# A change to a kernel

A Trainium2 kernel in raw Bass. Each change is traced through the code before it is run; then its result is given, and at the end why.

## The inputs

From the reference program:

~~~python
kernel_name = 'mk_lm_tower_d1_tok_ids1024_r4_0212c5'
~~~

The reference program's inputs, by name, type and shape:

~~~text
x: int32 [64, 128]
L0_tok_level_emb: float32 [32, 256]
L0_attn_Wq: float32 [256, 256]
L0_attn_Wkv: float32 [512, 256]
L0_attn_Wproj: float32 [256, 256]
L0_attn_bproj: float32 [256]
L0_ffn_gate_w: float32 [8, 256]
L0_ffn_gate_b: float32 [8]
L0_ffn_expert_w: float32 [8, 256, 256]
L0_ffn_expert_b: float32 [8, 256]
~~~

## The kernel

This version passes the check below. Parts that the changes do not touch are left out, as marked.

~~~python
from contextlib import ExitStack
import concourse.bass as bass
from concourse import mybir
F32, F32R, BF16 = mybir.dt.float32, mybir.dt.float32r, mybir.dt.bfloat16
I8, I16, I32 = mybir.dt.int8, mybir.dt.int16, mybir.dt.int32
ALU = mybir.AluOpType
ACT = mybir.ActivationFunctionType
AX = mybir.AxisListType
B, N, C = 64, 128, 256
L, H, D = 32, 16, 16
E, K = 8, 2
SCALE_EMB, EPS = 0.15, 1e-5
OPEN, CLOSE = (40, 91, 123), (41, 93, 125)
QF = 16.0
KC = C // 128
H4 = H // 4
YT = E // 2
GB = 8
NG = B // GB
GS = 32
NT = NG * GS // 128
QG = NG // NT
S = NG * GS
NPASS = GB * L // GS
Y_PARTS = YT + 1
ROUNDS = GB // 2
FAR = 4096.0
def layer_kernel(nc, x, emb, wqT, wkT, wvT, wpT, bproj, gwT, gb, ew, eb, out, lev_dram):
    ctx = ExitStack()
    with ctx:
        def sb(name, shape, dt=F32):
            return ctx.enter_context(nc.sbuf_tensor(name, shape, dt))
        def sem(name):
            return ctx.enter_context(nc.semaphore(name))
# ... lines 35 to 44 left out
        ones = sb("ones", [128, 128], BF16)
        below = [sb(f"below_{i}", [B, B], BF16) for i in range(2)]
        upto = [sb(f"upto_{i}", [B, B], BF16) for i in range(2)]
        ident = sb("ident", [128, 128], BF16)
# ... lines 49 to 68 left out
        ews = sb("ews", [128, YT, KC, 2 * C])
        ewh, ewl = sb("ewh", [128, 2, KC, 2 * C], F32R), sb("ewl", [128, 2, KC, 2 * C], F32R)
# ... lines 71 to 131 left out
        xT = sb("xT", [128, NT, KC, 128])
# ... lines 133 to 145 left out
        gate_x = sb("gate_x", [128, NT, E])
# ... lines 147 to 149 left out
        acc = sb("acc", [128, NT, 2, C])
# ... lines 151 to 154 left out
        ps = ctx.enter_context(nc.psum_tensor("ps", [128, 8, 512], F32))
        bank = [ps[:, i, :] for i in range(8)]
# ... lines 157 to 174 left out
        ps_lg = [bank[3 + 2 * t][:, 0:E] for t in range(NT)]
        ps_gT = [bank[4 + t][0:96, 128:256] for t in range(NT)]
        ps_bias = [bank[4 + t][:, 256:512] for t in range(NT)]
        Y_BANK = (6, 6), (2, 2), (7, 7), (6, 2), (7, 7), (1, 1), (6, 6), (7, 1)
        Y_READ = (0, 0), (0, 0), (0, 0), (2, 4), (6, 6), (0, 0), (7, 7), (10, 12)
        X_BANK = (0, 3, 4, 2), (1, 5, 6, 7)
        tok_in, emb_in, emb4_in, bp_in = sem("tok_in"), sem("emb_in"), sem("emb4_in"), sem("bp_in")
        w_in = {n: sem(f"w{n}_in") for n in "kqvp"}
        gw_in, gb_in, eb_in = sem("gw_in"), sem("gb_in"), sem("eb_in")
        ew_in = [sem(f"ew_in{n}") for n in range(YT)]
        lev_out, stored = sem("lev_out"), sem("stored")
        levB_in = [sem(f"levB_in{t}") for t in range(NT)]
        part_ready, col_ready, mhalf_ready = sem("part_ready"), sem("col_ready"), sem("mhalf_ready")
# ... lines 188 to 191 left out
        embs_ready, hb_ready, ext1_ready = sem("embs_ready"), sem("hb_ready"), sem("ext1_ready")
        lower_ready, sid_ready, hi_ready, mean_ready, parts_ready = (
            sem("lower_ready"), sem("sid_ready"), sem("hi_ready"), sem("mean_ready"), sem("parts_ready"))
        ewl_ready, xl_ready = sem("ewl_ready"), sem("xl_ready")
        pad_ready, eb3_ready, gate3_ready = sem("pad_ready"), sem("eb3_ready"), sem("gate3_ready")
# ... lines 197 to 206 left out
        zh8_ready, zh_ready, joined = sem("zh8_ready"), sem("zh_ready"), sem("joined")
        high_ready, low_ready = sem("high_ready"), sem("low_ready")
# ... lines 209 to 225 left out
        ewh_ready, xh_ready = sem("ewh_ready"), sem("xh_ready")
# ... lines 227 to 236 left out
        def by_act(n):
            return n % 4 < (3, 4, 4, 4)[n // 4] if n < QG * ROUNDS else n % 2 == 0
        def x_bank(t, r, i):
            return bank[X_BANK[t * (1 - r % 2)][i]]
        def rounds_before(t, r):
            n = ROUNDS * t + r
            return n if t == 0 else n - 1
        WARM = 1, 2, 1, 1
        MOVES = NT * ROUNDS * QG
        ACT_MOVES = sum(by_act(n) for n in range(MOVES))
        DVE_MOVES = MOVES - ACT_MOVES
        def act_moved(n):
            return sum(by_act(m) for m in range(n))
        def first_batch(n):
            t, r, i = n // (QG * ROUNDS), n // QG % ROUNDS, n % QG
            return GB * (QG * t + i) + 2 * r
        block = ctx.enter_context(nc.Block())
        @block.sync
        def _(sp):
            sp.dma_start(tok[:, :], x).then_inc(tok_in, 16)
            sp.dma_start(w_f["k"][:, :, :], wkT).then_inc(w_in["k"], 16)
            sp.dma_start(emb4[:, :], emb.rearrange("(a l) c -> a l c", a=1).broadcast_to([4, L, C])).then_inc(emb4_in, 16)
            sp.dma_start(w_f["v"][:, :, :], wvT).then_inc(w_in["v"], 16)
            sp.dma_start(bp[:, :], bproj.rearrange("(a c) -> a c", a=1).broadcast_to([128, C])).then_inc(bp_in, 16)
            sp.dma_start(w_f["p"][:, :, :], wpT).then_inc(w_in["p"], 16)
            sp.dma_start(gw[:, :, :], gwT).then_inc(gw_in, 16)
            sp.dma_start(gbB[:, :], gb.rearrange("(a e) -> a e", a=1).broadcast_to([128, E])).then_inc(gb_in, 16)
            for n in range(2):
                sp.dma_start(ews[:, n, :, :], ew[:, n]).then_inc(ew_in[n], 16)
            sp.wait_ge(pad_ready, 1)
            for part in range(3):
                sp.dma_start(ebs[32 * part:32 * part + E, :], eb).then_inc(eb_in, 16)
            sp.wait_ge(sid_ready, 1)
            sp.dma_start(lev_dram, sid[:, :]).then_inc(lev_out, 16)
            for n in range(2, YT):
                sp.dma_start(ews[:, n, :, :], ew[:, n]).then_inc(ew_in[n], 16)
            sp.wait_ge(lev_out, 16)
            for t in range(NT):
                for a in range(QG):
                    g = QG * t + a
                    sp.dma_start(levB[32 * a:32 * a + 32, t, :],
                                 lev_dram[GB * g:GB * (g + 1), :].rearrange("(a j) n -> a (j n)", a=1)
                                 .broadcast_to([32, GB * N])).then_inc(levB_in[t], 16)
            for n in range(MOVES):
                if by_act(n):
                    sp.wait_ge(act_staged, act_moved(n + 1))
                else:
                    sp.wait_ge(dve_staged, n + 1 - act_moved(n))
                b0 = first_batch(n)
                sp.dma_start(out[b0:b0 + 2].rearrange("b (p h) c -> (b p) (h c)", h=2),
                             stage[:, b0:b0 + 2, :].rearrange("p b c -> p (b c)")).then_inc(stored, 16)
            sp.wait_ge(deep_ready, 1)
            more = sp.value_load(deep[0:1, 0:1], min_val=0, max_val=B)
            with sp.If(more > 0):
                sp.wait_ge(dve_staged, DVE_MOVES + (NPASS - 1) * MOVES)
                for g in range(B // 4):
                    for b0 in (4 * g, 4 * g + 2):
                        sp.dma_start(out[b0:b0 + 2].rearrange("b (p h) c -> (b p) (h c)", h=2),
                                     stage[:, b0:b0 + 2, :].rearrange("p b c -> p (b c)")).then_inc(stored, 16)
                sp.wait_ge(stored, 16 * (MOVES + B // 2))
            sp.wait_ge(stored, 16 * MOVES)
        @block.gpsimd
        def _(pool):
            p = nc.gpsimd
            p.iota(part_i[:, :], pattern=[[0, 1]], base=0, channel_multiplier=1).then_inc(part_ready, 1)
            p.iota(col[:, :], pattern=[[1, 128]], base=0, channel_multiplier=0,
                   allow_small_or_imprecise_dtypes=True).then_inc(col_ready, 1)
            p.memset(ones[:, :], 1.0).then_inc(ones_ready, 1)
            p.memset(scan_in[:, :, 1], float(L - 1)).then_inc(scan_const, 1)
            p.memset(zeros[:, :], 0.0).then_inc(scan_const, 1)
# ... lines 307 to 310 left out
            p.iota(gcol[:, :, :], pattern=[[-GB * int(FAR), NG], [1, GS]], base=0, channel_multiplier=int(FAR),
                   allow_small_or_imprecise_dtypes=True).then_inc(gcol_ready, 1)
            p.iota(lev_table[:, :, :, :], pattern=[[0, 1], [1, L], [0, 16]], base=0, channel_multiplier=0,
                   allow_small_or_imprecise_dtypes=True).then_inc(table_ready, 1)
            pool.wait_ge(mhalf_ready, 1)
            pool.wait_ge(ve1_ready, 1)
# ... lines 317 to 326 left out
            p.iota(scol[:, :, :], pattern=[[0, NG], [1, GS]], base=0, channel_multiplier=0,
                   allow_small_or_imprecise_dtypes=True).then_inc(scol_ready, 1)
            p.affine_select(lower[:, :, :], ones[:, 0:E * E].rearrange("p (e f) -> p e f", e=E), pattern=[[1, E], [-1, E]],
                            compare_op=ALU.is_ge, fill=0.0, base=-1, channel_multiplier=0).then_inc(lower_ready, 1)
# ... lines 331 to 338 left out
            def projection_mean():
                pool.wait_ge(wb_ready["p"], KC)
                p.tensor_scalar(wp_mean[:, :], wp_sum[:, :], -1 / C, None, ALU.mult).then_inc(mean_ready, 1)
                pool.wait_ge(mean_ready, 1)
                p.tensor_scalar(mean_parts[:, 0, :], wp_mean[:, :], 1.0, None, ALU.mult).then_inc(hi_ready, 1)
                pool.wait_ge(hi_ready, 1)
                p.tensor_tensor(mean_parts[:, 1, :], wp_mean[:, :], mean_parts[:, 0, :], ALU.subtract)\
                    .then_inc(parts_ready, 1)
            def low_biases():
                pool.wait_ge(eb_high, 1)
                pool.wait_ge(zh_ready, 1)
                pool.wait_ge(ext1_ready, 2)
                p.tensor_tensor(eb3[32:64, :], ebs[32:64, :], eb3[32:64, :].bitcast(F32), ALU.subtract).then_inc(eb3_ready, 1)
                pool.wait_ge(eb3_ready, 1)
            def one_block(blk):
                pool.wait_ge(ex_ready, NT * (blk + 1))
                pool.wait_ge(cnt2_ready, blk + 1)
                for half in range(2):
                    if half == 0:
                        pool.wait_ge(ext_ready, blk + 1)
                    else:
                        if isinstance(blk, int):
                            projection_mean()
                            pool.wait_ge(v_ready, 1)
                        pool.wait_ge(pc_ready, 2 * NT * blk + 2)
                    hs = slice(half * H // 2, (half + 1) * H // 2)
                    p.tensor_tensor(ext[:, 1, hs], ex[:, 1, hs], cnt2[:, 1:2, :].broadcast_to([128, H // 2, L]), ALU.mult)\
                        .then_inc(ext1_ready, 1)
                first = isinstance(blk, int)
                if first:
                    low_biases()
                def deviation(t):
                    pool.wait_ge(ve2_ready, NT * blk + t + 1)
                    p.tensor_tensor(rs2[:, t:t + 1], ve2[:, t:t + 1], mhalf[:, :], ALU.pow).then_inc(rs2_ready, 1)
                def low_gates(t):
                    pool.wait_ge(gate_high, NT * blk + t + 1)
                    p.tensor_tensor(gate3[:, t, 2, 0:E], gate[:, t], gate3[:, t, 0, 0:E].bitcast(F32), ALU.subtract)\
                        .then_inc(gate3_ready, 1)
                def low_weights(n, k):
                    pool.wait_ge(ewh_ready, KC * (n - 2) + k + 1)
                    for half in range(2):
                        at = slice(half * C, (half + 1) * C)
                        p.tensor_tensor(ewl[:, n - 2, k, at], ews[:, n, k, at], ewh[:, n - 2, k, at].bitcast(F32),
                                        ALU.subtract).then_inc(ewl_ready, 1)
                deviation(0)
                low_gates(0)
                if first:
                    low_weights(2, 0)
                    low_weights(2, 1)
                    low_weights(3, 0)
                pool.wait_ge(xh_ready, KC * (blk + 1))
                p.tensor_tensor(xl[:, :, :], xT[:, 1], xh[:, :, :].bitcast(F32), ALU.subtract).then_inc(xl_ready, 1)
                deviation(1)
                if first:
                    low_weights(3, 1)
                low_gates(1)
            one_block(0)
            pool.wait_ge(deep_ready, 1)
            more = pool.value_load(deep[0:1, 0:1], min_val=0, max_val=B)
            with pool.If(more > 0):
                with pool.Fori(1, NPASS) as blk:
# ... lines 400 to 403 left out
        def _(act):
# ... lines 405 to 407 left out
            def to_int8(n):
                act.wait_ge(w_in[n], 16)
                a.activation(w_8[n][:, :, :], w_f[n][:, :, :], ACT.Copy, scale=QF).then_inc(w8_ready[n], 1)
            def to_bf16(n):
                act.wait_ge(w8_ready[n], 1)
                a.activation(w_b[n][:, :, :], w_8[n][:, :, :], ACT.Copy, scale=1 / QF).then_inc(wb_ready[n], 1)
            to_int8("k")
            to_bf16("k")
            act.wait_ge(xq8_ready, 1)
            a.activation(xq[:, :], xq8[:, :], ACT.Copy, scale=1 / QF).then_inc(xq_ready, 1)
            to_int8("q")
            to_bf16("q")
            act.wait_ge(k_ps, 1)
            a.activation(k8[:, :, :], ps_k, ACT.Copy, scale=QF).then_inc(k8_ready, 1)
            act.wait_ge(k8_ready, 1)
            a.activation(kb[:, :, :], k8[:, :, :], ACT.Copy, scale=1 / QF).then_inc(kb_ready, 1)
            act.wait_ge(q_ps, 1)
            a.activation(q8[:, :, :], ps_q, ACT.Copy, scale=QF).then_inc(q8_ready, 1)
            act.wait_ge(q8_ready, 1)
            a.activation(qb[:, :, :], q8[:, :, :], ACT.Copy, scale=1 / QF).then_inc(qb_ready, 1)
            to_int8("v")
            act.wait_ge(s_ps, 1)
            a.activation(s8[:, :, :].rearrange("p (a h) l -> p a (h l)", a=2), ps_s, ACT.Copy, scale=D ** -0.5 * QF).then_inc(s8_ready, 1)
            act.wait_ge(s8_ready, 1)
            a.activation(sb16[:, :, :], s8[:, :, :], ACT.Copy).then_inc(s16_ready, 1)
            to_bf16("v")
            act.wait_ge(hb_ready, 1)
            a.activation(hb_copy[:, :], hb[:, :], ACT.Copy, scale=-1 / C, accum_out=hb_mean[:, :]).then_inc(hb_mean_ready, 1)
            def one_block(blk):
                first = isinstance(blk, int)
# ... lines 438 to 444 left out
                if first:
                    act.wait_ge(v_ps, 1)
                    a.activation(v8[:, :], ps_v, ACT.Copy, scale=QF).then_inc(v8_ready, 1)
                    to_int8("p")
                    act.wait_ge(w8_ready["p"], 1)
# ... lines 450 to 452 left out
                def heads_down(t, halves):
                    for half in halves:
                        act.wait_ge(pT_ps, 2 * (NT * blk + t) + half + 1)
                        a.activation(pcT[:, t, 2 * half:2 * half + 2], ps_pT[half], ACT.Copy).then_inc(pcT_ready, 1)
                def values(t):
                    act.wait_ge(z_ps, KC * (NT * blk + t) + (1, KC)[t])
                    if t == 0:
                        a.activation(z8[:, t, 0], ps_z[t][0], ACT.Copy).then_inc(z8_ready, 1)
                        act.wait_ge(z8_ready, NT * blk + 1)
                        a.activation(zq[:, t, 0], z8[:, t, 0], ACT.Copy, scale=1 / QF).then_inc(zq_ready, 1)
                    else:
                        a.activation(z8[:, t], ps_z1, ACT.Copy).then_inc(z8_ready, 1)
                        act.wait_ge(z8_ready, NT * blk + NT)
                        a.activation(zq[:, t], z8[:, t], ACT.Copy, scale=1 / QF).then_inc(zq_ready, 1)
                def high_weights(n, k):
                    a.activation(ewh[:, n - 2, k], ews[:, n, k], ACT.Copy).then_inc(ewh_ready, 1)
                def transposed(t):
                    for k in range(KC):
                        act.wait_ge(xT_ps, KC * (NT * blk + t) + k + 1)
                        a.activation(xT[:, t, k], ps_xT[t][k], ACT.Copy).then_inc(xT_ready, 1)
                def transposed_high():
                    act.wait_ge(xT_ready, KC * NT * (blk + 1))
                    for k in range(KC):
                        a.activation(xh[:, k], xT[:, 1, k], ACT.Copy).then_inc(xh_ready, 1)
                def residual(t):
                    act.wait_ge(st2_ready, NT * blk + t + 1)
                    a.activation(h1[:, t], ps_h[t], ACT.Copy).then_inc(h1_ready, 1)
                def gate_parts(t):
                    act.wait_ge(gate_ready, 2 * (NT * blk + t + 1))
                    a.activation(gate3[:, t, 0:2, 0:E], gate[:, t:t + 1].broadcast_to([128, 2, E]), ACT.Copy)\
                        .then_inc(gate_high, 1)
                def gates(t):
                    act.wait_ge(gT_ps, NT * blk + t + 1)
                    a.activation(gateT[:, t], ps_gT[t], ACT.Copy).then_inc(gateT_ready, 1)
                def exponentials(t):
                    act.wait_ge(top_ready, NT * blk + t + 1)
                    a.activation(exg[:, t], lgm[:, t], ACT.Exp).then_inc(exg_ready, 1)
                def picks(t):
                    if first:
                        act.wait_ge(levB_in[t], 16 * QG)
                    a.activation(apart[:, :], levB[:, t, :], ACT.Abs, bias=lev_n[:, :]).then_inc(apart_ready, 1)
                    act.wait_ge(apart_ready, NT * blk + t + 1)
                    a.activation((pick0, pick)[t][:, :, :].rearrange("p j n -> p (j n)"), apart[:, :], ACT.Relu, bias=1.0,
                                 scale=-1.0).then_inc(pick_ready, 1)
                def move(t, r, groups=range(QG)):
                    for i in groups:
                        n = QG * (ROUNDS * t + r) + i
                        if by_act(n):
                            act.wait_ge(o_ps, n + 1)
                            b0 = first_batch(n)
                            a.activation(stage[:, b0:b0 + 2, :].rearrange("p b c -> p (b c)"), x_bank(t, r, i),
                                         ACT.Copy).then_inc(act_staged, 1)
                heads_down(0, range(1))
                values(0)
                transposed(0)
                if first:
                    act.wait_ge(eb_in, 48)
                    act.wait_ge(pad_ready, 2)
                    a.activation(eb3[:, :], ebs[:, :], ACT.Copy).then_inc(eb_high, 1)
                picks(0)
                residual(0)
                heads_down(1, range(2))
                exponentials(0)
                if first:
                    act.wait_ge(ew_in[2], 16)
                    high_weights(2, 0)
                    high_weights(2, 1)
                gate_parts(0)
                values(1)
                gates(0)
                picks(1)
                if first:
                    act.wait_ge(ew_in[3], 16)
                    high_weights(3, 0)
                transposed(1)
                transposed_high()
                if first:
                    high_weights(3, 1)
                if first:
                    move(0, 0)
                residual(1)
                exponentials(1)
                if first:
                    move(0, 1, range(2))
# ... lines 537 to 554 left out
        def _(dve):
            v = nc.vector
            done = [0]
            def mark(ins):
                done[0] += 1
                ins.then_inc(dve_s, 1)
                return done[0]
            def need(n):
                dve.wait_ge(dve_s, n)
# ... lines 564 to 569 left out
            dve.wait_ge(col_ready, 1)
            v.tensor_scalar(ident[:, :], col[:, :], part_f[:, 0:1], None, ALU.is_equal).then_inc(ident_ready, 1)
            v.tensor_scalar(turn[:, 0:1], part_f[0:B, 4:5], FAR, None, ALU.mult)
            t1 = mark(v.tensor_scalar(last[:, :], part_f[0:B, 4:5], 7.0, FAR, ALU.is_equal, ALU.mult))
# ... lines 574 to 619 left out
            def one_hot(j):
                v.tensor_tensor(onehot[:, :, :, j], levT[:, :].rearrange("p (g a j) -> p g a j", g=4, a=1)[:, :, :, j]
                                .broadcast_to([128, 4, L, 8]), lev_table[:, :, :, j].broadcast_to([128, 4, L, 8]),
                                ALU.is_equal).then_inc(onehot_ready, 1)
            one_hot(slice(0, 8))
            need(o1)
            def key_blocks():
                dve.wait_ge(kb_ready, 1)
                v.tensor_tensor(k_blk[:, :, :, :], kb[:, :, :].rearrange("p k (h l) -> p k h l", h=1)
                                .broadcast_to([128, KC, 2, L]), mask_k[:, :].rearrange("p (k h l) -> p k h l", k=1, l=1)
                                .broadcast_to([128, KC, 2, L]), ALU.mult).then_inc(k_blk_ready, 1)
            def owners(blk):
                if isinstance(blk, int):
                    dve.wait_ge(gcol_ready, 1)
                v.tensor_scalar(past[:, :, :], gcol[:, :, :], span[:, 1:2], None, ALU.is_ge).then_inc(past_ready, 1)
                if isinstance(blk, int):
                    key_blocks()
                dve.wait_ge(past_ready, blk + 1)
                v.scalar_tensor_tensor(bsel[:, :, :], gcol[:, :, :], span[:, 0:1], past[:, :, :], ALU.is_ge, ALU.subtract)\
                    .then_inc(bsel_ready, 1)
# ... lines 640 to 642 left out
            def one_block(blk):
# ... lines 644 to 683 left out
                def sixteenths(t):
                    dve.wait_ge(rden_ready, NT * blk + t + 1)
                    for half in range(2):
                        hs = slice(half * H // 2, (half + 1) * H // 2)
                        v.tensor_tensor(p16[:, t, hs], ex[:, t, hs], rden[:, t, hs].rearrange("p (h l) -> p h l", l=1)
                                        .broadcast_to([128, H // 2, L]), ALU.mult).then_inc(p16_ready, 1)
                def counted(t):
                    for half in range(2):
                        hs = slice(half * H // 2, (half + 1) * H // 2)
                        dve.wait_ge(p16_ready, 2 * (NT * blk + t) + half + 1)
                        v.tensor_tensor(pc[:, t, hs], p16[:, t, hs], cnt2[:, t:t + 1, :].broadcast_to([128, H // 2, L]),
                                        ALU.mult).then_inc(pc_ready, 1)
# ... lines 696 to 698 left out
                if first:
                    dve.wait_ge(v8_ready, 1)
                    v.tensor_tensor(v_blk[:, :, :, :], v8[:, :].rearrange("p (i b d) -> p i b d", i=H4, b=4),
                                    mask_v[:, :].rearrange("p (i b d) -> p i b d", i=1, d=1)
                                    .broadcast_to([128, H4, 4, D]), ALU.mult).then_inc(v_ready, 1)
                    dve.wait_ge(deep_ps, 1)
                    v.tensor_copy(deep[:, :], ps_deep).then_inc(deep_ready, 1)
# ... lines 706 to 711 left out
                def row_stats(t):
                    dve.wait_ge(h_ps, NT * blk + t + 1)
                    v.bn_stats(st2[:, t], ps_h[t]).then_inc(st2_ready, 1)
                    dve.wait_ge(st2_ready, NT * blk + t + 1)
                    if not first:
                        v.memset(tick[0:1, 0:1], 0.0)
                    v.bn_aggr(mv2[:, t], st2[:, t]).then_inc(mv2_ready, 1)
                    dve.wait_ge(mv2_ready, NT * blk + t + 1)
                    v.tensor_scalar(ve2[:, t:t + 1], mv2[:, t, 1:2], EPS, None, ALU.add).then_inc(ve2_ready, 1)
                def gating(t):
# ... lines 722 to 731 left out
                    e = l.rearrange("p (e a) -> p e a", a=1).broadcast_to([128, E, E])
                    v.tensor_reduce(ntop[:, t:t + 1], l, axis=AX.X, op=ALU.max, negate=True).then_inc(ntop_ready, 1)
                    v.tensor_tensor(eq[:, t], f, e, ALU.is_equal).then_inc(eq_ready, 1)
                    v.tensor_tensor(gt[:, t], f, e, ALU.is_gt)
# ... lines 736 to 751 left out
                        .then_inc(gate_ready, 1)
                    v.tensor_scalar(gate[:, t], kept[:, t], grec[:, t:t + 1], None, ALU.mult).then_inc(gate_ready, 1)
                def combine(t, n):
                    s = YT * t + n
                    dve.wait_ge(y_ps, Y_PARTS * (NT * blk + t) + n + 1)
                    for odd in range(2):
                        e = 2 * n + odd
                        at, g = acc[:, t, odd, :], gate_x[:, t, e:e + 1]
                        y = bank[Y_BANK[s][odd]][:, odd * C:(odd + 1) * C]
                        if e == 0:
                            dve.wait_ge(gate_ready, 2 * (NT * blk + t) + 1)
                            ins = v.tensor_scalar(at, y, g, None, ALU.mult)
                        elif e == 1:
                            dve.wait_ge(h1_ready, NT * blk + t + 1)
# ... lines 766 to 770 left out
                def join(t):
                    dve.wait_ge(y_read, E * (NT * blk + t) + 4)
                    v.tensor_tensor(acc[:, t, 0, :], acc[:, t, 0, :], acc[:, t, 1, :], ALU.add).then_inc(joined, 1)
                def third(t):
                    n = NT * blk + t + 1
                    s = YT * t + 2
                    dve.wait_ge(y_ps, Y_PARTS * (n - 1) + 3)
                    for odd in range(2):
                        if odd == 0:
                            dve.wait_ge(joined, n)
                        else:
                            dve.wait_ge(y_read, E * (n - 1) + 5)
                        e = 4 + odd
                        v.scalar_tensor_tensor(acc[:, t, 1 - odd, :], bank[Y_BANK[s][odd]][:, odd * C:(odd + 1) * C],
                                               gate_x[:, t, e:e + 1], acc[:, t, odd, :], ALU.mult, ALU.add).then_inc(y_read, 1)
                def bias(t):
                    dve.wait_ge(bias_ps, NT * blk + t + 1)
                    dve.wait_ge(y_read, E * (NT * blk + t) + 6)
                    v.tensor_tensor(acc[:, t, 1, :], ps_bias[t], acc[:, t, 0, :], ALU.add).then_inc(biased, 1)
                def result(t):
                    n = NT * blk + t + 1
                    for odd, to, before in ((0, acc[:, t, 0, :], acc[:, t, 1, :]), (1, res[:, t], acc[:, t, 0, :])):
                        dve.wait_ge(y_ps, Y_PARTS * n - 1 + odd)
                        if odd == 0:
                            dve.wait_ge(biased, n)
                        else:
                            dve.wait_ge(y_read, E * n - 1)
                        e = E - 2 + odd
                        ins = v.scalar_tensor_tensor(to, bank[Y_BANK[YT * (t + 1) - 1][odd]][:, odd * C:(odd + 1) * C],
                                                     gate_x[:, t, e:e + 1], before, ALU.mult, ALU.add)
                        ins.then_inc(y_read, 1)
                def move(t, r):
                    for i in range(QG):
                        n = QG * (ROUNDS * t + r) + i
                        if first and by_act(n):
                            continue
                        dve.wait_ge(o_ps, MOVES * blk + n + 1)
                        b0 = first_batch(n % MOVES)
                        at = stage[:, b0:b0 + 2, :].rearrange("p b c -> p (b c)")
                        if first:
                            v.tensor_copy(at, x_bank(t, r, i)).then_inc(dve_staged, 1)
                        else:
                            v.tensor_tensor(at, at, x_bank(t, r, i), ALU.add).then_inc(dve_staged, 1)
                sums(1)
                row_stats(0)
# ... lines 816 to 826 left out
                dve.wait_ge(high_ready, blk + 1)
                v.tensor_tensor(res_part[1][:, :], res[:, 0], res_part[0][:, :].bitcast(F32), ALU.subtract).then_inc(low_ready, 1)
                row_stats(1)
                move(0, 0)
# ... lines 831 to 848 left out
                    one_block(blk)
                dve.wait_ge(y_read, E * NT * NPASS)
            dve.wait_ge(y_read, E * NT)
        @block.tensor
        def _(pe):
            mm = nc.tensor.matmul
            def warm(n, b, w=4):
                for _ in range(n):
                    mm(bank[b].rearrange("p (a c) -> p a c", a=4)[:, 0:w], ident[:, :],
                       ones[:, :].rearrange("p (a c) -> p a c", a=1).broadcast_to([128, w, 128]), start=True, stop=True)
            pe.wait_ge(ident_ready, 1)
            pe.wait_ge(lev_ready, 1)
            nc.tensor.transpose(ps_levT, lev[:, :], ident[0:B, 0:B]).then_inc(levT_ps, 1)
            pe.wait_ge(used_ready, 1)
            pe.wait_ge(below_ready, 2)
            mm(ps_off[:, 0:1], below[1][:, :], used[:, :], start=True, stop=True)
            mm(ps_off[:, 1:2], upto[1][:, :], used[:, :], start=True, stop=True).then_inc(off_ps, 1)
            pe.wait_ge(xq_ready, 1)
            for k in range(KC):
# ... lines 868 to 877 left out
            def counts(j0, j1):
                for j in range(j0, j1):
                    ins = mm(ps_cnt[:, j:j + 1], onehot[:, :, :, :].rearrange("p g l j -> p (g l) j")[:, :, j],
                             ones[:, 0:1], start=True, stop=True)
                return ins
# ... lines 883 to 899 left out
            def one_block(blk):
# ... lines 901 to 904 left out
                if not first:
                    pe.wait_ge(bsel_ready, blk + 1)
                    mm(ps_l, off16[:, :].broadcast_to([B, 128]), rows, start=True, stop=True).then_inc(l_ps, 1)
                pe.wait_ge(lsel_ready, blk + 1)
                if first:
# ... lines 910 to 935 left out
                def embedded():
                    if first:
                        pe.wait_ge(hbc_ready, 1)
                        pe.wait_ge(hb_ready, 1)
                    quarter = [slice(32 * i, 32 * i + 32) for i in range(4)]
                    rows = [slice(128 * t, 128 * t + 128) for t in range(NT)]
                    for m in range(KC):
                        q = quarter[2 + m]
                        mm(ps_xT[0][m], hbc[q, 128 * m:128 * m + 128], selF[q, rows[0]], start=True, stop=False,
                           skip_group_check=True)
                    for t in range(NT):
                        mm(ps_h[t], selF[quarter[t], rows[t]], hb[quarter[t], :], start=True, stop=False, skip_group_check=True)
                    for m in range(KC):
                        q = quarter[m]
                        mm(ps_xT[1][m], hbc[q, 128 * m:128 * m + 128], selF[q, rows[1]], start=False, stop=False,
                           skip_group_check=True)
                def heads_down(t):
                    for i in range(H4):
                        if i % 2 == 0:
                            pe.wait_ge(pc_ready, 2 * (NT * blk + t) + i // 2 + 1)
                        if first and t == 0 and i == 2:
                            pe.wait_ge(v8_ready, 1)
                        ins = nc.tensor.transpose(ps_pT[i // 2][:, i % 2, :],
                                                  pc[:, t, 4 * i:4 * i + 4, :].rearrange("p h l -> p (h l)"), ident[:, :])
                        if i % 2:
                            ins.then_inc(pT_ps, 1)
                def values(t):
                    pe.wait_ge(pcT_ready, (2 * NT - 1) * blk + 2 * t + 1)
                    pe.wait_ge(half_ready, blk + 1)
                    if first and t == 0:
                        pe.wait_ge(v_ready, 1)
                        pe.wait_ge(deep_ready, 1)
                    if t == 1:
                        pe.wait_ge(lg_ready, NT * blk + 1)
                    for i in range(H4):
                        at = 64 * (i % 2)
                        ins = mm(ps_z[t][i // 2][at:at + 64, :], v_blk[:, i].rearrange("p a d -> p (a d)"), pcT[:, t, i, :],
                                 start=True, stop=True)
                        if i % 2:
                            ins.then_inc(z_ps, 1)
                def project_down(t):
                    pe.wait_ge(zq_ready, NT * blk + t + 1)
                    if first and t == 0:
                        pe.wait_ge(wb_ready["p"], KC)
                        pe.wait_ge(parts_ready, 1)
                    if t == 1:
                        pe.wait_ge(h1_ready, NT * blk + 1)
                    for m in range(KC):
                        for k in range(KC):
                            if t == 0 and m == 0 and k == 1:
                                pe.wait_ge(zh_ready, blk + 1)
                            mm(ps_xT[t][m], w_b["p"][:, k, 128 * m:128 * m + 128], zq[:, t, k, :], start=False, stop=False,
                               skip_group_check=True)
                        for part in range(2):
                            for k in range(KC):
                                ins = mm(ps_xT[t][m], mean_parts[:, part, k:k + 1].broadcast_to([128, 128]), zq[:, t, k, :],
                                         start=False, stop=(part == 1 and k == KC - 1), skip_group_check=True)
                        ins.then_inc(xT_ps, 1)
                def project(t):
                    if t == 1:
                        pe.wait_ge(xT_ready, KC * NT * (blk + 1))
                    for k in range(KC):
                        ins = mm(ps_h[t], zq[:, t, k, :], w_b["p"][:, k, :], start=False, stop=(k == KC - 1),
                                 skip_group_check=True)
                    ins.then_inc(h_ps, 1)
                def logits(t):
                    pe.wait_ge(xT_ready, KC * (NT * blk + t + 1))
                    if first and t == 0:
                        pe.wait_ge(gw_in, 16)
                    for k in range(KC):
                        ins = mm(ps_lg[t], xT[:, t, k, :], gw[:, k, :], start=(k == 0), stop=(k == KC - 1))
                    ins.then_inc(lg_ps, 1)
                def gates(t):
                    if first and t == 0:
                        pe.wait_ge(identF_ready, 1)
                    pe.wait_ge(gate3_ready, NT * blk + t + 1)
                    nc.tensor.transpose(ps_gT[t], gate3[:, t].rearrange("p a e -> p (a e)").bitcast(F32), identF[:, :])\
                        .then_inc(gT_ps, 1)
                def bias(t):
                    if first and t == 0:
                        pe.wait_ge(eb3_ready, 1)
                    pe.wait_ge(gateT_ready, NT * blk + t + 1)
                    mm(ps_bias[t], gateT[:, t], eb3[:, :], start=True, stop=True).then_inc(bias_ps, 1)
                def in_parts(o, n, ks, at):
                    pe.wait_ge(xl_ready, blk + 1)
                    for k in ks:
                        if first:
                            pe.wait_ge(ewl_ready, 2 * (KC * n + k + 1))
                        mm(o, xh[:, k], ewh[:, n, k, at], start=(k == 0), stop=False)
                        mm(o, xh[:, k], ewl[:, n, k, at], start=False, stop=False)
                        ins = mm(o, xl[:, k], ewh[:, n, k, at], start=False, stop=(k == KC - 1))
                    return ins
                def experts(t, n, ks=range(KC)):
                    s = YT * t + n
                    if Y_READ[s][0] and 0 in ks:
                        pe.wait_ge(y_read, E * NT * blk + Y_READ[s][0])
                    if s == 5 and 0 in ks:
                        pe.wait_ge(h1_ready, NT * (blk + 1))
                    if first and t == 0:
                        pe.wait_ge(ew_in[n], 16)
                    if s == 6:
                        ins = in_parts(bank[Y_BANK[s][0]], 0, ks, slice(0, 2 * C))
                        if KC - 1 in ks:
                            ins.then_inc(y_ps, 1)
                        return
                    for k in ks:
                        if n == 0:
                            pe.wait_ge(xT_ready, KC * (NT * blk + t) + k + 1)
                        ins = mm(bank[Y_BANK[s][0]], xT[:, t, k, :], ews[:, n, k, :], start=(k == 0), stop=(k == KC - 1))
                    if KC - 1 in ks:
                        ins.then_inc(y_ps, 1)
                def last_expert(t, odd):
                    s = YT * (t + 1) - 1
                    pe.wait_ge(y_read, E * NT * blk + Y_READ[s][odd])
                    if first and t == 0 and odd == 0:
                        pe.wait_ge(ew_in[YT - 1], 16)
                    o = slice(odd * C, (odd + 1) * C)
                    if t == 1:
                        in_parts(bank[Y_BANK[s][odd]][:, o], 1, range(KC), o).then_inc(y_ps, 1)
                        return
                    for k in range(KC):
                        ins = mm(bank[Y_BANK[s][odd]][:, o], xT[:, t, k, :], ews[:, YT - 1, k, o],
                                 start=(k == 0), stop=(k == KC - 1))
                    ins.then_inc(y_ps, 1)
                def expand(t, r, groups=range(QG)):
                    if r == 0:
                        pe.wait_ge(pick_ready, NT * blk + t + 1)
                        if t == 0:
                            pe.wait_ge(high_ready, blk + 1)
                        else:
                            pe.wait_ge(y_read, E * (NT * blk + t + 1))
                    done = QG * rounds_before(t, r)
                    if t == 0 and r == 0:
                        pe.wait_ge(h1_ready, NT * blk + 1)
                        pe.wait_ge(xT_ready, KC * NT * (blk + 1))
                    elif first:
                        pe.wait_ge(act_staged, act_moved(done))
                        pe.wait_ge(dve_staged, done - act_moved(done))
                    else:
                        pe.wait_ge(dve_staged, DVE_MOVES + MOVES * (blk - 1) + done)
                    parts = [part[:, :] for part in res_part] if t == 0 else [res[:, t, :]]
                    for n, rows in enumerate(parts):
                        if n == 1:
                            pe.wait_ge(low_ready, blk + 1)
                        for half in range(2):
                            for i in groups:
                                q = slice(32 * i, 32 * i + 32)
                                tokens = (pick0, pick)[t][q, 2 * r:2 * r + 2, :].rearrange("s b (p h) -> s h (b p)", h=2)
                                ins = mm(x_bank(t, r, i)[:, half * C:(half + 1) * C], tokens[:, half, :], rows[q, :],
                                         start=(n == 0 and half == 0), stop=(n == len(parts) - 1), skip_group_check=True)
                                if half == 1 and n == len(parts) - 1:
                                    ins.then_inc(o_ps, 1)
                k0, k1 = range(1), range(1, KC)
                pe.wait_ge(selF_ready, blk + 1)
                pe.wait_ge(ex_ready, NT * (blk + 1))
                embedded()
                if first:
                    warm(WARM[1], 4, 1)
                heads_down(0)
                if first:
                    warm(WARM[2], 6)
                values(0)
                if first:
                    warm(WARM[3], 5)
                project_down(0)
                project(0)
                experts(0, 0, k0)
                experts(0, 0, k1)
                logits(0)
                heads_down(1)
# ... lines 1106 to 1110 left out
                experts(0, 2, k1)
                bias(0)
                last_expert(0, 0)
                last_expert(0, 1)
                project_down(1)
                experts(1, 0, k0)
                expand(0, 0)
                project(1)
                logits(1)
                experts(1, 0, k1)
                expand(0, 1)
                experts(1, 1, k0)
                experts(1, 1, k1)
                gates(1)
# ... lines 1125 to 1141 left out
_INS = ["x", "emb", "wqT", "wkT", "wvT", "wpT", "bproj", "gwT", "gb", "ew", "eb"]
def kernel(**inputs):
# ... lines 1144 to 1146 left out
    def by_channel(w):
        return np.asarray(w).T.reshape(KC, 128, -1).transpose(1, 0, 2)
# ... lines 1149 to 1165 left out
    args = [nc.dram_tensor(n, a.shape, mybir.dt.from_np(a.dtype), kind="ExternalInput").ap() for n, a in arrays.items()]
    out = nc.dram_tensor("out", (B, N, C), F32, kind="ExternalOutput").ap()
    lev_dram = nc.dram_tensor("lev_dram", (B, N), BF16, kind="Internal").ap()
# ... lines 1169 to 1172 left out
~~~

## The check

Each version is built for the chip and then run in the instruction-level simulator with its race detector on. The run must end, and the outputs must be finite and agree with the reference within bounds. A version can fail by a data race, a semaphore race, a deadlock, NaN or inf, wrong values, a read of memory that it has not written, or a refusal by the build. The simulator fills memory that was never written with NaN and refuses most reads of bytes that still belong to an earlier tile. The race detector takes semaphore waits and drains, with what follows from them, as order. Queue order serves between TensorE's matmuls and transposes, except in the row-tile case below; on another engine it does not order a compute instruction's write after an earlier compute instruction's read, whatever the distance. It also counts as data races, when nothing orders them, two engines on one PSUM bank and 32-partition quadrant, reads included; two matmuls from different row tiles of one tiling mode into one bank and quadrant; and two Pool instructions in which different Q7 cores both read or both write the same 16 partitions, the cores being counted from each operand's start partition. A wait on an engine's compute instruction covers its earlier compute instructions. Most reads of SBUF or PSUM bytes last written under another tensor's name are refused, padding included.

## Change 1, to the kernel above

~~~diff
--- before.py
+++ after.py
@@ -178,6 +178,7 @@
         Y_BANK = (6, 6), (2, 2), (7, 7), (6, 2), (7, 7), (1, 1), (6, 6), (7, 1)
         Y_READ = (0, 0), (0, 0), (0, 0), (2, 4), (6, 6), (0, 0), (7, 7), (10, 12)
         X_BANK = (0, 3, 4, 2), (1, 5, 6, 7)
+        PAIR = (0, 1, 2, 3), (2, 3, 0, 1)
         tok_in, emb_in, emb4_in, bp_in = sem("tok_in"), sem("emb_in"), sem("emb4_in"), sem("bp_in")
         w_in = {n: sem(f"w{n}_in") for n in "kqvp"}
         gw_in, gb_in, eb_in = sem("gw_in"), sem("gb_in"), sem("eb_in")
@@ -241,7 +242,7 @@
         def rounds_before(t, r):
             n = ROUNDS * t + r
             return n if t == 0 else n - 1
-        WARM = 1, 2, 1, 1
+        WARM = 2, 1, 1
         MOVES = NT * ROUNDS * QG
         ACT_MOVES = sum(by_act(n) for n in range(MOVES))
         DVE_MOVES = MOVES - ACT_MOVES
@@ -347,7 +348,7 @@
             def low_biases():
                 pool.wait_ge(eb_high, 1)
                 pool.wait_ge(zh_ready, 1)
-                pool.wait_ge(ext1_ready, 2)
+                pool.wait_ge(ewl_ready, 2)
                 p.tensor_tensor(eb3[32:64, :], ebs[32:64, :], eb3[32:64, :].bitcast(F32), ALU.subtract).then_inc(eb3_ready, 1)
                 pool.wait_ge(eb3_ready, 1)
             def one_block(blk):
@@ -365,8 +366,6 @@
                     p.tensor_tensor(ext[:, 1, hs], ex[:, 1, hs], cnt2[:, 1:2, :].broadcast_to([128, H // 2, L]), ALU.mult)\
                         .then_inc(ext1_ready, 1)
                 first = isinstance(blk, int)
-                if first:
-                    low_biases()
                 def deviation(t):
                     pool.wait_ge(ve2_ready, NT * blk + t + 1)
                     p.tensor_tensor(rs2[:, t:t + 1], ve2[:, t:t + 1], mhalf[:, :], ALU.pow).then_inc(rs2_ready, 1)
@@ -375,22 +374,26 @@
                     p.tensor_tensor(gate3[:, t, 2, 0:E], gate[:, t], gate3[:, t, 0, 0:E].bitcast(F32), ALU.subtract)\
                         .then_inc(gate3_ready, 1)
                 def low_weights(n, k):
-                    pool.wait_ge(ewh_ready, KC * (n - 2) + k + 1)
+                    pool.wait_ge(ewh_ready, KC * n + k + 1)
                     for half in range(2):
+                        if n == 1 and k == half:
+                            pool.wait_ge((joined, low_ready)[k], 1)
                         at = slice(half * C, (half + 1) * C)
-                        p.tensor_tensor(ewl[:, n - 2, k, at], ews[:, n, k, at], ewh[:, n - 2, k, at].bitcast(F32),
+                        p.tensor_tensor(ewl[:, n, k, at], ews[:, n, k, at], ewh[:, n, k, at].bitcast(F32),
                                         ALU.subtract).then_inc(ewl_ready, 1)
+                if first:
+                    low_weights(0, 0)
+                    low_biases()
                 deviation(0)
+                if first:
+                    low_weights(0, 1)
                 low_gates(0)
                 if first:
-                    low_weights(2, 0)
-                    low_weights(2, 1)
-                    low_weights(3, 0)
+                    low_weights(1, 0)
+                    low_weights(1, 1)
                 pool.wait_ge(xh_ready, KC * (blk + 1))
                 p.tensor_tensor(xl[:, :, :], xT[:, 1], xh[:, :, :].bitcast(F32), ALU.subtract).then_inc(xl_ready, 1)
                 deviation(1)
-                if first:
-                    low_weights(3, 1)
                 low_gates(1)
             one_block(0)
             pool.wait_ge(deep_ready, 1)
@@ -465,7 +468,8 @@
                         act.wait_ge(z8_ready, NT * blk + NT)
                         a.activation(zq[:, t], z8[:, t], ACT.Copy, scale=1 / QF).then_inc(zq_ready, 1)
                 def high_weights(n, k):
-                    a.activation(ewh[:, n - 2, k], ews[:, n, k], ACT.Copy).then_inc(ewh_ready, 1)
+                    act.wait_ge(ew_in[n], 16)
+                    a.activation(ewh[:, n, k], ews[:, n, k], ACT.Copy).then_inc(ewh_ready, 1)
                 def transposed(t):
                     for k in range(KC):
                         act.wait_ge(xT_ps, KC * (NT * blk + t) + k + 1)
@@ -502,8 +506,12 @@
                             b0 = first_batch(n)
                             a.activation(stage[:, b0:b0 + 2, :].rearrange("p b c -> p (b c)"), x_bank(t, r, i),
                                          ACT.Copy).then_inc(act_staged, 1)
+                if first:
+                    high_weights(0, 0)
                 heads_down(0, range(1))
                 values(0)
+                if first:
+                    high_weights(0, 1)
                 transposed(0)
                 if first:
                     act.wait_ge(eb_in, 48)
@@ -514,20 +522,14 @@
                 heads_down(1, range(2))
                 exponentials(0)
                 if first:
-                    act.wait_ge(ew_in[2], 16)
-                    high_weights(2, 0)
-                    high_weights(2, 1)
+                    high_weights(1, 0)
+                    high_weights(1, 1)
                 gate_parts(0)
                 values(1)
                 gates(0)
                 picks(1)
-                if first:
-                    act.wait_ge(ew_in[3], 16)
-                    high_weights(3, 0)
                 transposed(1)
                 transposed_high()
-                if first:
-                    high_weights(3, 1)
                 if first:
                     move(0, 0)
                 residual(1)
@@ -755,8 +757,8 @@
                     s = YT * t + n
                     dve.wait_ge(y_ps, Y_PARTS * (NT * blk + t) + n + 1)
                     for odd in range(2):
-                        e = 2 * n + odd
-                        at, g = acc[:, t, odd, :], gate_x[:, t, e:e + 1]
+                        e, g = 2 * n + odd, 2 * PAIR[t][n] + odd
+                        at, g = acc[:, t, odd, :], gate_x[:, t, g:g + 1]
                         y = bank[Y_BANK[s][odd]][:, odd * C:(odd + 1) * C]
                         if e == 0:
                             dve.wait_ge(gate_ready, 2 * (NT * blk + t) + 1)
@@ -780,7 +782,7 @@
                             dve.wait_ge(joined, n)
                         else:
                             dve.wait_ge(y_read, E * (n - 1) + 5)
-                        e = 4 + odd
+                        e = 2 * PAIR[t][2] + odd
                         v.scalar_tensor_tensor(acc[:, t, 1 - odd, :], bank[Y_BANK[s][odd]][:, odd * C:(odd + 1) * C],
                                                gate_x[:, t, e:e + 1], acc[:, t, odd, :], ALU.mult, ALU.add).then_inc(y_read, 1)
                 def bias(t):
@@ -795,7 +797,7 @@
                             dve.wait_ge(biased, n)
                         else:
                             dve.wait_ge(y_read, E * n - 1)
-                        e = E - 2 + odd
+                        e = 2 * PAIR[t][YT - 1] + odd
                         ins = v.scalar_tensor_tensor(to, bank[Y_BANK[YT * (t + 1) - 1][odd]][:, odd * C:(odd + 1) * C],
                                                      gate_x[:, t, e:e + 1], before, ALU.mult, ALU.add)
                         ins.then_inc(y_read, 1)
@@ -852,10 +854,10 @@
         @block.tensor
         def _(pe):
             mm = nc.tensor.matmul
-            def warm(n, b, w=4):
+            def warm(n, b):
                 for _ in range(n):
-                    mm(bank[b].rearrange("p (a c) -> p a c", a=4)[:, 0:w], ident[:, :],
-                       ones[:, :].rearrange("p (a c) -> p a c", a=1).broadcast_to([128, w, 128]), start=True, stop=True)
+                    mm(bank[b].rearrange("p (a c) -> p a c", a=4), ident[:, :],
+                       ones[:, :].rearrange("p (a c) -> p a c", a=1).broadcast_to([128, 4, 128]), start=True, stop=True)
             pe.wait_ge(ident_ready, 1)
             pe.wait_ge(lev_ready, 1)
             nc.tensor.transpose(ps_levT, lev[:, :], ident[0:B, 0:B]).then_inc(levT_ps, 1)
@@ -1041,7 +1043,8 @@
                     for k in ks:
                         if n == 0:
                             pe.wait_ge(xT_ready, KC * (NT * blk + t) + k + 1)
-                        ins = mm(bank[Y_BANK[s][0]], xT[:, t, k, :], ews[:, n, k, :], start=(k == 0), stop=(k == KC - 1))
+                        ins = mm(bank[Y_BANK[s][0]], xT[:, t, k, :], ews[:, PAIR[t][n], k, :], start=(k == 0),
+                                 stop=(k == KC - 1))
                     if KC - 1 in ks:
                         ins.then_inc(y_ps, 1)
                 def last_expert(t, odd):
@@ -1089,14 +1092,12 @@
                 pe.wait_ge(selF_ready, blk + 1)
                 pe.wait_ge(ex_ready, NT * (blk + 1))
                 embedded()
-                if first:
-                    warm(WARM[1], 4, 1)
                 heads_down(0)
                 if first:
-                    warm(WARM[2], 6)
+                    warm(WARM[1], 6)
                 values(0)
                 if first:
-                    warm(WARM[3], 5)
+                    warm(WARM[2], 5)
                 project_down(0)
                 project(0)
                 experts(0, 0, k0)
@@ -1114,8 +1115,8 @@
                 last_expert(0, 1)
                 project_down(1)
                 experts(1, 0, k0)
+                project(1)
                 expand(0, 0)
-                project(1)
                 logits(1)
                 experts(1, 0, k1)
                 expand(0, 1)
~~~

### Trace

1. Hunks in order.
   - `PAIR` added.
   - `WARM` goes from four entries to three, with entry 0 now 2.
   - `low_biases` waits `ewl_ready` 2 instead of `ext1_ready` 2, and its call moves later.
   - Pool `low_weights` indexes pairs 0 and 1 instead of 2 and 3, adds waits on `joined` and `low_ready`, and is called in new places.
   - ACT `high_weights` takes the `ew_in[n]` wait and is called for pairs 0 and 1, two of its calls earlier.
   - DVE `combine`, `third` and `result` pick `gate_x` through `PAIR`.
   - `warm` loses `w`, and the warm on bank 4 after `embedded()` goes.
   - PE `experts` picks `ews` through `PAIR`.
   - `project(1)` moves before `expand(0, 0)`.

2. Expert arithmetic. For t=0, `PAIR[0]` is the identity. For t=1, s=4 uses pair 2, s=5 pair 3, s=6 `in_parts(..., 0, ...)`, and s=7 `in_parts(..., 1, ...)`. `PAIR[1] = (2, 3, 0, 1)` gives exactly these. Gates: `combine` n=0,1 take gate_x 4,5 and 6,7; `third` takes 0,1; `result` takes 2,3. Each product meets its own gate. In `at, g = acc[...], gate_x[:, t, g:g + 1]` the right side is evaluated with the integer `g` first. The `e == 0` and `e == 1` branches still go by slot, which is what the first-accumulation logic needs. Part of `combine` is left out; its visible naming uses `g`. The bias is a separate product over all the gates and is unaffected.

3. Who writes `ewh` and `ewl` before they are read? ACT increments `ewh_ready` in the order (0,0), (0,1), (1,0), (1,1), giving 1 to 4. Pool waits `KC * n + k + 1`, which is 1, 2, 3, 4. Pool increments `ewl_ready` twice per part, giving 2, 4, 6, 8 in the same order. PE waits `2 * (KC * n + k + 1)`, which is 2, 4 for s=6 and 6, 8 for s=7. Both tensors hold two pairs, so indices 0 and 1 fit. The `F32R` outputs have the same form as before.

4. Are the `ews` bytes loaded in time? ACT now waits `ew_in[n]` inside `high_weights`, for n=0 and 1, which sync issues before its first wait. Pool's read of `ews` follows through `ewh_ready`. PE reads pairs 2 and 3 for t=1 with no wait at that point; `experts(0, 2)` already waited `ew_in[2]` and `last_expert(0, 0)` waited `ew_in[3]` on the same queue. Covered.

5. Does `low_biases` lose an order on Pool? Its operands start at partition 32, so its core numbering differs from that of 128-partition instructions. The Trainium skill's GPSIMD page says consecutive Pool instructions are no barrier between the cores. The instructions right before it are the second `ext` half and `low_weights(0, 0)`. `ewl_ready` 2 is the second half of that last one, and a wait on it covers the earlier ones. Afterwards `pool.wait_ge(eb3_ready, 1)` stands before `deviation(0)`. The replacement covers more than the old wait would have here.

6. Could the new Pool waits form a cycle?
   - `low_weights(0, 0)` needs ACT's first action in the block, which waits only for a DMA.
   - `low_biases` needs `eb_high`, behind ACT `transposed(0)`, hence PE `project_down(0)`; that needs `parts_ready`, already issued by Pool in the `ext` loop.
   - `low_weights(0, 1)` needs ACT after `values(0)`, also earlier than `eb_high`.
   - `low_gates(0)` precedes the wait on `joined`.

7. `joined` 1 needs `y_read` 4, that is, slots 0 and 1 of t=0, whose gates need `deviation(0)`, already issued. `low_ready` 1 needs `res[:, 0]`, which needs `bias(0)` (through `eb3_ready` and `gate3_ready` 1, both earlier on Pool) and `last_expert(0, ...)`. None of these reads `ewl` or `xl`. Some DVE lines before `low_ready` are left out; the printed neighbours need nothing later from Pool. Then `xl`, `deviation(1)` and `low_gates(1)` follow; the users of `xl` and `low_gates(1)`, `in_parts` and `gates(1)`, stand later on PE. No cycle.

8. ACT order: `high_weights(1, *)` before `gate_parts(0)` waits only for `ew_in[1]`. `move(0, 0)` waits for `expand(0, 0)`, which needs `h1_ready` 1, `pick_ready` 1 and `xT_ready` 4, all earlier on ACT, plus `high_ready` and `low_ready`. `high_ready`'s producer is not printed, but this dependence is unaltered. It closes.

9. `project(1)` ahead of `expand(0, 0)`: what order is lost? It no longer follows PE's waits on `pick_ready`, `high_ready` and `low_ready`. The definition of `ps_h` is left out, but the code constrains it: `ps_h[1]` stays open from `embedded()`, and `expand(0, 0)` used to start groups in banks 0, 3, 4, 2 before it was finished, so it cannot lie there. Banks 5, 6 and 7 take full-bank starts in between. Bank 1 remains, agreeing with s=5's wait on `h1_ready` 2.

10. Readers of bank 1 at that time: a `ps_xT[1]` part, sharing the row quarter in `embedded()`, read by ACT. `project(1)` itself waits `xT_ready` 4, which covers that read. DVE `row_stats(1)` reads after `h_ps` 2, ACT `residual(1)` after `st2_ready` 2, and `experts(1, 1)` rewrites the bank only after `h1_ready` 2. The expand banks are different, so the PSUM bank rule of the Trainium skill's PSUM page is kept.

11. Does DVE jam? `row_stats(1)` comes after `low_ready` and needs `h_ps` 2. `project(1)` no longer stands behind `expand(0, 0)`, so it arrives sooner. `expand(0, 0)` needs `low_ready`, before `row_stats(1)` on DVE. Both are satisfiable.

12. The removed warm on bank 4 wrote columns 0 to 127 only, with no semaphore. The readers of bank 4 whose place is printed take columns 128 to 511 written by `gates` and `bias`, or full expand groups starting with `start=True`. The remaining printed `warm` calls write banks 6 and 5 with the same width and a count of 1, as entries 2 and 3 did. `WARM[0]` is used in left-out lines; printed uses now index 1 and 2 only. One extra repeat there is a same-queue PE rewrite.

13. Later passes: every `low_weights`, `high_weights` and `low_biases` call is under `first`, while `PAIR` is compile-time, so `ewh` and `ewl` persist with the right pairs. `in_parts` still waits `xl_ready` `blk + 1`. Counts per pass of `y_ps`, `y_read` and `gate3_ready` are unaltered. No semaphore gains a second incrementing engine.

14. Weighing: no fault found. The riskiest access is `project(1)`'s earlier write beside ACT's reads of `ps_xT[1]`, closed by `pe.wait_ge(xT_ready, KC * NT * (blk + 1))`; next is the Pool core order at `eb3`, closed by `pool.wait_ge(ewl_ready, 2)`. The remaining doubt lies in left-out lines. The forecast is that the version passes.

Verdict before the run: it passes the check (chance of passing: 88 in 100).

### Result

The version passed the check.

## Why change 1 passed

A near version failed with a data race:

~~~text
RaceCondition: Serialization hazard (Pool instruction with Q7 core 2 reading SBUF partitions 32-47 then Pool instruction with Q7 core 0 reading SBUF partitions 32-47): the earlier instruction is Pool instruction #32 and engine Pool is only synchronized with Pool instructions through #30 when the current instruction issues; two Q7 cores both reading, or both writing, the same 16 SBUF partitions at the same time can corrupt data and hang the Pool engine (seen on trn2 hardware). Make the Pool engine wait for the earlier instruction's completion before it issues the current one.
Earlier instruction:
[cut]
~~~

From that version to this one:

~~~diff
--- before.py
+++ after.py
@@ -349,5 +349,5 @@
                 pool.wait_ge(eb_high, 1)
                 pool.wait_ge(zh_ready, 1)
-                pool.wait_ge(ext1_ready, 2)
+                pool.wait_ge(ewl_ready, 2)
                 p.tensor_tensor(eb3[32:64, :], ebs[32:64, :], eb3[32:64, :].bitcast(F32), ALU.subtract).then_inc(eb3_ready, 1)
                 pool.wait_ge(eb3_ready, 1)
~~~

It holds because `low_biases` waits for the right Pool instruction. The change puts `low_weights(0, 0)`, two 128-partition `tensor_tensor` instructions, between the `ext` halves and `low_biases`, whose operands are `ebs[32:64, :]` and `eb3[32:64, :]`. Q7 cores are counted from each operand's start partition, so core 0 handles partitions 32-47 in `low_biases`, while core 2 handles them in a 128-partition instruction. The rule, stated by the message, is that two cores both reading the same 16 partitions need a completion wait between the instructions.

`pool.wait_ge(ewl_ready, 2)` is met only by the second half of `low_weights(0, 0)`, and a wait on an engine's compute instruction covers its earlier compute instructions.

The near version differs only in keeping `pool.wait_ge(ext1_ready, 2)`. That covers through the second `ext` half, likely #30. The message has #32, core 2, then a core 0 read of partitions 32-47, with Pool synchronized only through #30. #32 is then likely the second half of `low_weights(0, 0)`, and the current instruction likely the `eb3` subtraction. In the starting kernel `low_biases` came directly after the `ext` halves, so `ext1_ready` 2 sufficed. Afterwards `pool.wait_ge(eb3_ready, 1)` guards `deviation(0)`.

On a chip. No chip run of this version is shown, and a pass in the simulator leaves that open.

The trace in hindsight. Step 5 decided it: it names the start at partition 32, the two `low_weights(0, 0)` halves in between, and `ewl_ready` 2 as the wait that covers them; the near version's message bears this out. Step 6 has one false detail: `high_weights(0, 0)` is not ACT's first action in the block, since `act.wait_ge(v_ps, 1)`, the `v8` activation and `to_int8("p")` stand before it in `one_block`. Its finding of no cycle is not upset by these, because Pool has already waited for `v_ready`, which follows `v8_ready`, and `to_int8("p")` behind it waits only for a DMA. Steps 9 and 10 inferred the place of `ps_h[1]` in bank 1 from printed uses, since its definition is left out; steps 7, 8 and 12 also leaned on unprinted lines (part of DVE, the producer of `high_ready`, the use of `WARM[0]`). The pass shows that none of these broke this run.

To carry over. When a Pool instruction is moved or inserted before one whose operands start at another partition, check that the latter's wait counts the last Pool instruction now ahead of it, not the one formerly there.
